# A change to a kernel

A Trainium2 kernel in Tile. Each change is traced through the code before it is run; then its result is given, and at the end why.

## The inputs

From the reference program:

~~~python
kernel_name = 'mk_adj_preln_d4_adj_256_5be0ea'
~~~

The reference program's inputs, by name, type and shape:

~~~text
x: float32 [4096, 256]
adj: int32 [4096, 4096]
L0_gnn_W: float32 [256, 256]
L0_gnn_a: float32 [4, 128]
L1_gnn_W: float32 [256, 256]
L1_gnn_a: float32 [512, 1]
L2_gnn_weights: float32 [4, 256, 64]
L2_gnn_biases: float32 [4, 64]
L2_gnn_phis: float32 [4, 128, 1]
L3_gnn_Wq: float32 [256, 256]
L3_gnn_bq: float32 [256]
L3_gnn_Wk: float32 [256, 256]
L3_gnn_bk: float32 [256]
L3_gnn_Wv: float32 [256, 256]
L3_gnn_bv: float32 [256]
~~~

## The kernel

This version passes the check below. Parts that the changes do not touch are left out, as marked.

~~~python
from contextlib import ExitStack
import concourse.bass as bass
import concourse.tile as tile
from concourse import mybir
from concourse.bass import ts
from concourse.masks import make_identity
from concourse._compat import with_exitstack
F32 = mybir.dt.float32
F16 = mybir.dt.float16
BF16 = mybir.dt.bfloat16
I32 = mybir.dt.int32
AF = mybir.ActivationFunctionType
ALU = mybir.AluOpType
AX = mybir.AxisListType
PSUM = bass.MemoryType.PSUM
DRAM = bass.MemoryType.DRAM
P = 128
D = 256
KC = D // P
IB = 512
SUB = IB // P
JG = 4
EPS = 1e-5
NEG = -(2.0**100)
TO_L3 = 1e4 * 2.0**-100
LAG = 3
U32 = mybir.dt.uint32
F8 = mybir.dt.float8e4
CH = 256
TOPK = 24
CAPS = [
# ... lines 32 to 34 left out
MARK = 8192.0
FAR = -1e30
W = 264
WL = W + TOPK
ORDER = [b for k in range(16) for b in (k, 31 - k)]
FIRST = [31, 30, 29, 28, 0] + [b for k in range(1, 14) for b in (28 - k, k)] + [14]
RING = 36 * 512
AT_ONCE = 8
EARLY = 6
OWN = 2 * D + 12
ROW = OWN + TOPK + 4
RAW = 8
AHEAD = 4
BOUND = 4900.0
class Sparse:
    def __init__(self, ctx, tc, x, adj, out):
        self.ctx, self.tc, self.nc = ctx, tc, tc.nc
        self.x_in, self.adj, self.out = x, adj, out
        self.n = x.shape[0]
        self.nt = self.n // P
    def run(self, w0, a0, w1, a1, w2, b2, phi2, wq, bq, wk, bk, wv, bv):
        tc, nc = self.tc, self.nc
        with ExitStack() as ctx:
            const = self.const = ctx.enter_context(tc.tile_pool(name="s_const", bufs=1))
            self.dram = ctx.enter_context(tc.tile_pool(name="s_dram", bufs=1, space=DRAM))
            self.work = ctx.enter_context(tc.tile_pool(name="s_work", bufs=1))
            nc.scalar.preload_act_table_set("natural_log_exp_and_others")
            E = mybir.EngineType
            with tc.manual_schedule(engines={E.PE, E.DVE, E.Activation, E.SP}):
                self.given = (w1, a1, w2, b2, phi2, wq, bq, wk, bk, wv, bv)
                self.lists(w0, a0)
            return self.layers()
    def constants(self):
        nc, const = self.nc, self.const
        self.ident = const.tile([P, P], F32, name="s_ident")
        make_identity(nc, self.ident)
        self.ident_bf = const.tile([P, P], BF16, name="s_ident_bf")
        nc.vector.tensor_copy(self.ident_bf, self.ident)
        self.mark = const.tile([P, P], BF16, name="s_mark")
        nc.vector.tensor_scalar(self.mark, self.ident, MARK, None, ALU.mult)
        self.below = const.tile([P, P], BF16, name="s_below")
        ones = self.ones = const.tile([P, P], BF16, name="s_ones")
        nc.vector.memset(ones, 1.0)
        nc.vector.memset(self.below, -1.0)
        nc.gpsimd.affine_select(
            out=self.below, in_=self.below, pattern=[[-1, P]], compare_op=ALU.is_ge, fill=0.0,
            base=0, channel_multiplier=1,
        )
        self.eps = const.tile([P, 1], F32, name="s_eps")
        nc.vector.memset(self.eps, EPS)
    def load_w(self, name, w):
        w_sb = self.const.tile([P, KC, D], F32, name=f"s_w_{name}")
        if len(w.shape) == 3:
            for c in range(KC):
                self.nc.sync.dma_start(
                    out=w_sb[:, c, :].rearrange("p (h f) -> p h f", h=4),
                    in_=w[:, ts(c, P), :].rearrange("h p f -> p h f"),
                )
        else:
            self.nc.sync.dma_start(out=w_sb, in_=w.rearrange("(c p) f -> p c f", p=P))
        return w_sb
    def extended(self, name, w, a, H, bias=None):
        nc, const = self.nc, self.const
        per = D // H
        we = const.tile([P, KC, W], F32, name=f"s_we_{name}")
        nc.gpsimd.memset(we[:, :, D:W], 0.0)
        if len(w.shape) == 3:
            for c in range(KC):
# ... lines 103 to 108 left out
        ab = self.work.tile([P, 2, H, per], F32, name=f"s_a_{name}", tag="ab", bufs=2)
# ... lines 110 to 113 left out
        be = None
        rows = [(we[:, c, :]) for c in range(KC)]
        if bias is not None:
            be = const.tile([P, W], F32, name=f"s_be_{name}")
# ... lines 118 to 122 left out
        for i, r in enumerate(rows):
            if i and H == 4:
                yield
            for k, at in ((1, D), (0, D + H)):
                pr = self.work.tile([P, H, per], F32, name=f"s_wa_{name}_{i}_{k}", tag="wa")
# ... lines 128 to 132 left out
    def weights(self):
        nc, const = self.nc, self.const
        w1, a1, w2, b2, phi2, wq, bq, wk, bk, wv, bv = self.given
        second = self.extended("l1", w1, a1, 1)
        next(second)
        yield
        third = self.extended("l2", w2, phi2, 4, bias=b2)
        next(third)
        self.we1, _ = next(second)
        yield
        for made in third:
            yield
        self.we2, self.be2 = made
        self.wq = self.load_w("q", wq)
        self.wkv = const.tile([P, KC, 2 * D], F32, name="s_wkv")
        nc.sync.dma_start(out=self.wkv[:, :, 0:D], in_=wk.rearrange("(c p) f -> p c f", p=P))
        nc.sync.dma_start(out=self.wkv[:, :, D:], in_=wv.rearrange("(c p) f -> p c f", p=P))
        self.bqkv = const.tile([P, 3 * D], F32, name="s_bqkv")
        for k, v in enumerate((bq, bk, bv)):
            nc.sync.dma_start(
                out=self.bqkv[:, ts(k, D)],
                in_=v.rearrange("(o d) -> o d", o=1).partition_broadcast(P),
            )
        yield
    def tables(self):
        nc = self.nc
        self.tab = []
        for l in range(3):
            t = self.dram.tile([self.n + 1, WL if l == 1 else W], F32, name=f"s_tab{l}")
            self.tab.append(t)
        self.tab.append(self.dram.tile([self.n + 1, 2 * D], F32, name="s_tab3"))
        self.placed = self.dram.tile([self.n, ROW], F32, name="s_placed")
        raw = lambda name: self.pool.tile([P, self.n // 4], F32, name=name, tag="raw", bufs=RAW)
        none = raw("s_none")[0:1, : 2 * D]
# ... lines 167 to 175 left out
    def lists(self, w0, a0):
        tc, nc, nt, n = self.tc, self.nc, self.nt, self.n
        self.ok = self.const.tile([P, 8], F32, name="s_ok")
        nc.vector.memset(self.ok, 1.0)
        with ExitStack() as ctx:
            self.pool = ctx.enter_context(tc.tile_pool(name="s_scan", bufs=2))
            self.pacc = ctx.enter_context(tc.tile_pool(name="s_macc", bufs=4, space=PSUM))
            self.pp = ctx.enter_context(tc.tile_pool(name="s_mp", bufs=3, space=PSUM))
            self.pe = ctx.enter_context(tc.tile_pool(name="s_me", bufs=1, space=PSUM))
            self.top = self.pool.tile([P, nt, TOPK], F32, name="s_top", bufs=1)
            self.sums = self.pool.tile([P, nt, 4], F32, name="s_sums", bufs=1)
            self.keep = self.pool.tile([P, nt, ROW], F32, name="s_keep", bufs=1)
            self.ids = self.keep[:, :, OWN:].bitcast(U32)
            self.scan(w0, a0)
    def scan(self, w0, a0):
        nc, nt, n = self.nc, self.nt, self.n
        halves, groups = 2 * nt, nt // 4
        raw, low = {}, {}
        state = {"load": 0, "cast": 0}
        def load(upto):
            while state["load"] < min(upto, 4 * nt):
                q = state["load"]
                raw[q] = self.pool.tile([P, n // 4], I32, name=f"s_raw_{q}", tag="raw", bufs=RAW)
                nc.sync.dma_start(
                    out=raw[q], in_=self.adj[ts(q // 4, P), ts(q % 4, n // 4)]
                )
                state["load"] += 1
        def cast(upto):
            while state["cast"] < min(upto, 4 * nt):
                q = state["cast"]
                r, h = divmod(q, 4)
                if h == 0:
                    low[r] = self.pool.tile([P, n], F8, name=f"s_low_{r}", tag="low", bufs=5)
                nc.scalar.activation(
                    low[r][:, ts(h, n // 4)], raw.pop(q), AF.Copy, saturate=False,
                    accum_out=self.sums[:, r, h : h + 1],
                )
                state["cast"] += 1
        self.ident = self.const.tile([P, P], F32, name="s_ident")
        make_identity(nc, self.ident)
        self.eps = self.const.tile([P, 1], F32, name="s_eps")
        nc.vector.memset(self.eps, EPS)
        xl = lambda g: self.keep[:, 4 * g : 4 * (g + 1), 0:D]
        bring = lambda g: nc.sync.dma_start(
            out=xl(g),
            in_=self.x_in[4 * g * P : 4 * (g + 1) * P, :].rearrange("(t p) d -> p t d", p=P),
        )
        norms, scale = {}, {}
        def stats(g, k):
            if k == 0:
                norms[g] = self.norms_of(self.pool, xl(g), 4, f"t{g}")
            next(norms[g])
        def scaled(g):
            scale[g] = next(norms[g])
        bring(0)
        first = self.extended("l0", w0, a0, 4)
        next(first)
        self.tables()
        load(4)
# ... lines 235 to 237 left out
        for k in range(4):
            stats(0, k)
        next(norms[0])
        scaled(0)
        *_, (self.we0, _) = first
        cast(2)
        self.constants()
        for g in range(1, 3):
            for k in range(4):
                stats(g, k)
            next(norms[g])
            scaled(g)
            cast(2 * g + 2)
        later = self.weights()
        next(later)
        todo = {e: {} for e in ("act", "pe", "dve", "pool")}
        def plan(engine, at, *work):
            todo[engine].setdefault(at, []).extend(work)
        def run(engine, at):
            for work in todo[engine].pop(at, ()):
                work()
        def table(u):
            rn = scale[u // 2]
            h = self.pool.tile([P, 2, D], F32, name=f"s_h_t{u}", tag="h", bufs=2)
            for k in range(2):
                i = 2 * (u % 2) + k
                nc.scalar.activation(
                    h[:, k, :], self.keep[:, 2 * u + k, 0:D], AF.Relu,
                    bias=rn[:, 4 + i : 5 + i], scale=rn[:, i : i + 1],
                )
            yield
            pt = self.pp.tile([P, IB], F32, tag="ps", name=f"s_pt_t{u}")
# ... lines 270 to 273 left out
            ht = self.pool.tile([P, 2, KC, P], F32, name=f"s_ht_t{u}", tag="ht", bufs=2)
# ... lines 275 to 280 left out
            yield
        for u in range(2 * groups):
            stages = table(u)
            step = lambda stages=stages: next(stages)
            for engine, after in (("act", 0), ("pe", 1), ("act", 2), ("pe", 4), ("act", 5)):
                plan(engine, 2 * u + after, step)
        for g in range(3, groups):
            begin = 4 * (g - 3)
            for k in range(4):
                plan("dve", begin + k, lambda g=g, k=k: stats(g, k))
            plan("act", begin + 6, lambda g=g: next(norms[g]))
            plan("dve", begin + 8, lambda g=g: scaled(g))
        for r in range(nt):
            plan("pool", 8 * (r + 1), lambda r=r: self.number(r))
        whole, last = [], 0
        for j in range(nt // 2):
            begin = max(4 * (10 + j), 4 * (4 * j + 4))
            stages = self.early(j)
            step = lambda stages=stages: next(stages)
            plan("pool", begin, step)
            last = max(last + 13 if j else begin + 24, begin + 17)
            plan("dve", last, step)
            for k in range(3):
                plan("dve", last + 2 + k, step)
            for k in range(EARLY + 1):
                plan("pe", last + 6 + 2 * k, step)
            plan("act", last + 2 * EARLY + 8, step)
            whole.append(last + 2 * EARLY + 8)
        counted = 4 * (halves - 7)
        sorting = self.sort()
        plan("pe", counted, lambda: next(sorting))
        plan("dve", counted + 1, lambda: next(sorting))
        placed = 0
        end = max(whole)
        for at in range(end + 1):
            t, s = divmod(at, 4)
            r, half = divmod(t, 2)
            if s == 0:
                g = t - 3
                if 0 <= g < groups:
# ... lines 321 to 325 left out
                    )
                if t + 3 < groups:
                    bring(t + 3)
                if 2 <= t < 7:
                    next(later, None)
            if s in (0, 2):
                load(state["cast"] + RAW)
                cast(2 * t + 4 + min(10, max(0, t - 8)) + s // 2 + 1)
            run("act", at)
            run("pe", at)
            if t < halves:
                if s == 0 and half == 0:
                    cand = self.pool.tile(
                        [P, n // CH, 8], F32, name=f"s_cand_{r}", tag="cand", bufs=2
                    )
                self.marks(r, 4 * half + s, low[r], cand)
                if s == 3 and half == 1:
                    self.merge(r, cand)
            run("dve", at)
            run("pool", at)
            if t > halves - 6 and t not in (halves - 4, halves):
                upto = min(placed + (2 if s % 2 else 1), 12 if t < halves else nt)
                while placed < upto and whole[placed // 2] < at:
                    self.to_place(placed)
                    placed += 1
# ... lines 351 to 354 left out
    def constants(self):
        nc, const, pool = self.nc, self.const, self.pool
        nt, n = self.nt, self.n
        self.ident_bf = const.tile([P, P], BF16, name="s_ident_bf")
        nc.vector.tensor_copy(self.ident_bf, self.ident)
        self.mark = const.tile([P, P], BF16, name="s_mark")
        nc.vector.tensor_scalar(self.mark, self.ident, MARK, None, ALU.mult)
        G = n // IB
        of = [self.ident[:, k : k + 1] for k in range(3)]
        either = pool.tile([P, 2], F32, name="s_either", bufs=1)
        nc.vector.tensor_tensor(either[:, 0:1], of[0], of[1], ALU.add)
        nc.vector.tensor_scalar(either[:, 1:2], of[1], float(CH), None, ALU.mult)
        place = pool.tile([P, 2, CH], F32, name="s_place", bufs=1)
        nc.gpsimd.iota(
            place, pattern=[[0, 2], [-1, CH]], base=CH, channel_multiplier=0,
            allow_small_or_imprecise_dtypes=True,
        )
        places = self.places = const.tile([P, IB], BF16, name="s_places")
        halves = places.rearrange("p (k c) -> p k c", k=2)
        nc.vector.tensor_scalar(place, place, of[0], of[2], ALU.mult, ALU.add)
        nc.vector.tensor_scalar(halves[:, 0, :], place[:, 0, :], either[:, 1:2], None, ALU.add)
        nc.vector.tensor_copy(halves[:, 1, :], place[:, 1, :])
        tall = pool.tile([P, G], F32, name="s_tall", bufs=1)
        nc.gpsimd.iota(
            tall, pattern=[[-IB, G]], base=n - IB, channel_multiplier=0,
            allow_small_or_imprecise_dtypes=True,
        )
        short = pool.tile([P, G], F32, name="s_short", bufs=1)
        nc.vector.tensor_scalar(short, tall, of[2], either[:, 0:1], ALU.mult, ALU.add)
        stands = self.stands = const.tile([P, G, P], BF16, name="s_stands")
        nc.vector.tensor_copy(stands, short.unsqueeze(2).to_broadcast([P, G, P]))
        nc.gpsimd.memset(self.ids, n)
        own = pool.tile([P, nt], F32, name="s_own", bufs=1)
        nc.gpsimd.iota(
            own, pattern=[[P, nt]], base=0, channel_multiplier=1,
            allow_small_or_imprecise_dtypes=True,
        )
        nc.gpsimd.tensor_copy(self.ids[:, :, TOPK], own)
        self.below = const.tile([P, P], BF16, name="s_below")
        ones = self.ones = const.tile([P, P], BF16, name="s_ones")
        nc.gpsimd.memset(ones, 1.0)
        nc.gpsimd.memset(self.below, -1.0)
        nc.gpsimd.affine_select(
            out=self.below, in_=self.below, pattern=[[-1, P]], compare_op=ALU.is_ge, fill=0.0,
            base=0, channel_multiplier=1,
        )
    def marks(self, r, g, lo, cand):
        nc = self.nc
        pt = self.pacc.tile([P, IB], F32, tag="acc", name=f"s_pt_{r}_{g}")
        nc.tensor.matmul(pt, lhsT=self.mark, rhs=lo[:, ts(g, IB)], start=True, stop=False)
        if g == r // SUB:
            nc.tensor.matmul(
                pt[:, ts(r % SUB, P)], lhsT=self.ident_bf, rhs=self.mark, start=False, stop=False
            )
        nc.tensor.matmul(pt, lhsT=self.stands[:, g, :], rhs=self.places, start=False, stop=True)
        for k in range(IB // CH):
            nc.vector.max(out=cand[:, g * (IB // CH) + k, :], in_=pt[:, ts(k, CH)])
    def merge(self, r, cand):
        nc = self.nc
        v = cand.rearrange("p c e -> p (c e)")
        for k in range(TOPK // 8):
            m = self.top[:, r, ts(k, 8)]
            nc.vector.max(out=m, in_=v)
            if k + 1 < TOPK // 8:
                nc.vector.match_replace(out=v, in_to_replace=m, in_values=v, imm_value=0.0)
    def number(self, r):
        nc, n = self.nc, self.n
        ids = self.pool.tile([P, TOPK - 1], F32, name=f"s_ids_{r}", tag="ids")
        self.in_turn(
            nc.gpsimd.tensor_scalar(ids, self.top[:, r, 1:], MARK, MARK + n, ALU.max, ALU.min)
        )
        self.in_turn(
            nc.gpsimd.tensor_scalar(
                self.ids[:, r, 0 : TOPK - 1], ids, -1.0, MARK + n, ALU.mult, ALU.add
            )
        )
    def early(self, j):
        nc, pool = self.nc, self.pool
        E, H = EARLY, 4
        two = self.keep[:, 2 * j : 2 * j + 2, :]
        g = pool.tile([P, 2, E, W], F32, name=f"s_g_{j}", tag="g", bufs=3)
        for u in range(2):
            for k in range(E):
                self.fetched = self.in_turn(
                    self.fetch(g[:, u, k, :], self.tab[0], self.ids[:, 2 * j + u, k : k + 1])
                )
        yield
        most, src, tot = (two[:, :, 2 * D + k * H : 2 * D + (k + 1) * H] for k in range(3))
        e = pool.tile([P, 2, E + 1, H], F32, name=f"s_ee_{j}", tag="ee", bufs=2)
        nc.vector.tensor_tensor(e[:, :, E, :], most, src, ALU.add)
        nc.vector.tensor_tensor(
            e[:, :, :E, :], g[:, :, :, D : D + H],
            src.unsqueeze(2).to_broadcast([P, 2, E, H]), ALU.add,
        )
        nc.vector.scalar_tensor_tensor(e, e, 0.2, e, ALU.mult, ALU.max)
        by_head = e.rearrange("p u k h -> p u h k")
        nc.vector.tensor_reduce(most, by_head, AX.X, ALU.max)
        nc.vector.tensor_tensor(
            by_head, by_head, most.unsqueeze(3).to_broadcast([P, 2, H, E + 1]), ALU.subtract
        )
        p = self.pe.tile([P, 2, E + 1, H], F32, name=f"s_pe_{j}", tag="p", bufs=1)
        nc.scalar.activation(p, e, AF.Exp)
        yield
        nc.vector.tensor_reduce(tot, p.rearrange("p u k h -> p u h k"), AX.X, ALU.add)
        me = pool.tile([P, 2, D], F32, name=f"s_mee_{j}", tag="mee", bufs=2)
        nc.vector.tensor_tensor(
            me.rearrange("p u (h d) -> p u h d", h=H),
            two[:, :, D : 2 * D].rearrange("p u (h d) -> p u h d", h=H),
            p[:, :, E, :].unsqueeze(3).to_broadcast([P, 2, H, D // H]), ALU.mult,
        )
        for u in range(2):
            yield
            v = g[:, u, :, 0:D].rearrange("p k (h d) -> p k h d", h=H)
            nc.vector.tensor_tensor(
                v, v, p[:, u, 0:E, :].unsqueeze(3).to_broadcast([P, E, H, D // H]), ALU.mult
            )
        yield
        acc = self.pp.tile([P, IB], F32, name=f"s_ae_{j}", tag="ps")
        acc = acc.rearrange("p (u d) -> p u d", u=2)
        nc.tensor.matmul(acc, lhsT=self.ident, rhs=me, start=True, stop=False)
        yield
        for k in range(E):
            nc.tensor.matmul(
                acc, lhsT=self.ident, rhs=g[:, :, k, 0:D], start=False, stop=(k == E - 1)
            )
            yield
        nc.scalar.copy(two[:, :, D : 2 * D], acc)
        yield
    def norms_of(self, pool, x, m, name):
        nc = self.nc
        mv = pool.tile([P, m, 2], F32, name=f"s_mv_{name}", tag="mv", bufs=2)
        for k in range(m):
            st = pool.tile([P, 6], F32, name=f"s_st_{name}_{k}", tag="st", bufs=3)
            nc.vector.bn_stats(st, x[:, k, :] if m > 1 else x)
            nc.vector.bn_aggr(mv[:, k, :], st)
            if m > 1:
                yield None
        y = pool.tile([P, 3, m], F32, name=f"s_y_{name}", tag="y", bufs=2)
        nc.scalar.activation(y[:, 0, :], mv[:, :, 1], AF.Ln, bias=self.eps)
        nc.vector.tensor_scalar(y[:, 2, :], mv[:, :, 1], EPS, -0.5, ALU.add, ALU.mult)
        nc.scalar.activation(y[:, 1, :], y[:, 0, :], AF.Exp, scale=-0.5)
        yield None
        nc.vector.tensor_tensor(y[:, 0, :], y[:, 1, :], y[:, 1, :], ALU.mult)
        nc.vector.tensor_tensor(y[:, 0, :], y[:, 0, :], y[:, 2, :], ALU.mult)
        rn = pool.tile([P, 2 * m], F32, name=f"s_rn_{name}", tag="rn", bufs=2)
        nc.vector.scalar_tensor_tensor(
            rn[:, 0:m], y[:, 0, :], 1.5, y[:, 1, :], ALU.add, ALU.mult
        )
        nc.vector.scalar_tensor_tensor(
            rn[:, m:], mv[:, :, 0], -1.0, rn[:, 0:m], ALU.mult, ALU.mult
        )
        yield rn
    def sort(self):
        nc, nt = self.nc, self.nt
        lst = self.pool
        wide = lambda name: lst.tile([P, self.n // 4], F32, name=name, tag="raw", bufs=RAW)
        edges = self.edges = lst.tile([P, nt], F32, name="s_edges", bufs=1)
        nc.vector.tensor_reduce(edges, self.sums, AX.X, ALU.add)
        deg = lst.tile([P, nt], F32, name="s_deg", bufs=1)
        nc.vector.tensor_scalar(deg, edges, -1.0, float(TOPK), ALU.add, ALU.min)
        nc.vector.tensor_scalar(deg, deg, 0.0, None, ALU.max)
        Q = TOPK + 1
        num = lst.tile([P, Q], F32, name="s_num", bufs=1)
# ... lines 518 to 523 left out
        hot = lst.tile([P, Q, nt], BF16, name="s_hot", bufs=1)
# ... lines 525 to 530 left out
        total = [self.pp.tile([P, IB], F32, tag="ps", name=f"s_total{a}") for a, _ in parts]
        rank = [self.pacc.tile([P, IB], F32, tag="acc", name=f"s_rank{a}") for a, _ in parts]
# ... lines 533 to 549 left out
        posf = lst.tile([P, nt], F32, name="s_posf", bufs=1)
        nc.vector.tensor_reduce(posf, place.rearrange("p (q t) -> p t q", q=Q), AX.X, ALU.add)
        self.pos = lst.tile([P, nt], U32, name="s_pos", bufs=1)
# ... lines 553 to 555 left out
    def to_place(self, t):
        nc, tc = self.nc, self.tc
        i = nc.gpsimd.indirect_dma_start(
            out=self.placed[:, :],
            out_offset=bass.IndirectOffsetOnAxis(ap=self.pos[:, t : t + 1], axis=0),
            in_=self.keep[:, t, :], in_offset=None,
        )
        tc.add_manual_dep(
            i.ins, self.fetched.ins.name,
            mybir.DependencyInfo(mybir.DependencyClass.NoSync, mybir.DependencyReason.SCHED_ONLY),
            reason="turn",
        )
        tc.declare_no_dep(i.ins, group="placed", reason="places differ")
        tc.add_to_no_dep_group("placed", i.ins)
        self.sent.append(i.ins)
    def checks(self):
        nc, nt, ok, top, lst = self.nc, self.nt, self.ok, self.top, self.pool
        lim = lst.tile([P, TOPK], F32, name="s_lim", bufs=1)
# ... lines 574 to 577 left out
        over = lst.tile([P, TOPK], F32, name="s_over", bufs=1)
        nc.vector.tensor_tensor(over, self.ran[:, 0:TOPK, nt - 1], lim, ALU.is_le)
        nc.vector.tensor_reduce(ok[:, 3:4], over, AX.X, ALU.min)
        some = lst.tile([P, self.n // 4], F32, name="s_some", tag="raw", bufs=RAW)
        some = some[:, : nt * TOPK].rearrange("p (t k) -> p t k", t=nt)
        nc.vector.tensor_scalar(some, top, MARK, None, ALU.is_gt)
        have = lst.tile([P, nt], F32, name="s_have", bufs=1)
# ... lines 585 to 591 left out
    def reload(self):
        nc, tc, nt, n = self.nc, self.tc, self.nt, self.n
        by_place = self.placed.rearrange("(b p) k -> p b k", p=P)
        near = self.near = self.big.tile([P, nt, 32], U32, name="s_near")
        for a, b in ((0, 2), (nt - 2, nt), (2, nt - 2)):
# ... lines 597 to 600 left out
            if a == 0:
                for i in self.sent:
                    tc.add_manual_dep(
# ... lines 604 to 611 left out
        self.own_f = self.big.tile([P, nt], F32, name="s_own_f")
        nc.vector.tensor_copy(self.own_f, near[:, :, TOPK])
        where = self.big.tile([P, nt], F32, name="s_place_of")
# ... lines 615 to 619 left out
        self.away = self.big.tile([P, nt, TOPK], F32, name="s_away")
# ... lines 621 to 623 left out
    def normed(self, pool, xt, name, into=None):
        stages = self.norms_of(pool, xt, 1, name)
        next(stages)
        yield None
        rn = next(stages)
        h = into
        if h is None:
            h = pool.tile([P, D], F32, name=f"s_h_{name}", tag="h", bufs=2)
        self.nc.scalar.activation(h, xt, AF.Relu, bias=rn[:, 1:2], scale=rn[:, 0:1])
        yield h
    def turned(self, pool, h, name):
        nc = self.nc
        ht = pool.tile([P, KC, P], F32, name=f"s_ht_{name}", tag="ht", bufs=3)
        pt = self.pp.tile([P, IB], F32, tag="ps", name=f"s_pht_{name}")
        for c in range(KC):
            nc.tensor.transpose(pt[:, ts(c, P)], h[:, ts(c, P)], self.ident)
        yield None
        nc.scalar.copy(ht, pt[:, : KC * P].rearrange("p (c r) -> p c r", c=KC))
        yield ht
    def times(self, ht, w, width, name):
        ps = self.pp.tile([P, IB], F32, tag="ps", name=f"s_ps_{name}")
        for c in range(KC):
            self.nc.tensor.matmul(
                ps[:, :width], lhsT=ht[:, c, :], rhs=w[:, c, :],
                start=(c == 0), stop=(c == KC - 1),
            )
        return ps[:, :width]
    def fetch(self, out, table, idx):
        return self.nc.gpsimd.indirect_dma_start(
            out=out, out_offset=None, in_=table[:, :],
            in_offset=bass.IndirectOffsetOnAxis(ap=idx, axis=0),
        )
    def in_turn(self, i):
        self.tc.keep_in_program_order(i)
        return i
    def send(self, table, idx, in_):
        self.nc.gpsimd.indirect_dma_start(
            out=table[:, :], out_offset=bass.IndirectOffsetOnAxis(ap=idx, axis=0),
            in_=in_, in_offset=None,
        )
    def own(self, b):
        return self.near[:, b, TOPK : TOPK + 1]
    def layers(self):
        tc, nc, nt = self.tc, self.nc, self.nt
        with ExitStack() as ctx:
            big = self.big = ctx.enter_context(tc.tile_pool(name="s_big", bufs=1))
            self.pool = ctx.enter_context(tc.tile_pool(name="s_main", bufs=2))
            self.pacc = ctx.enter_context(tc.tile_pool(name="s_pacc", bufs=4, space=PSUM))
            shares = ctx.enter_context(tc.tile_pool(name="s_pe", bufs=1, space=PSUM))
            self.pp = ctx.enter_context(tc.tile_pool(name="s_pp", bufs=3, space=PSUM))
            self.turns = 0
            self.shares = shares.tile([P, IB], F32, name="s_shares")
            rx = big.tile([P, nt, D + WL], F32, name="s_rx")
# ... lines 677 to 681 left out
            self.ring = big.tile([P, RING], F32, name="s_ring")
            self.eself = big.tile([P, nt, 4], F32, name="s_eself")
            self.norms = big.tile([P, 2, nt], F32, name="s_norms")
            self.both = big.tile([P, nt], F32, name="s_both")
# ... lines 686 to 690 left out
    def slots(self, l, b):
        return max(CAPS[b] - EARLY, 0) if l == 0 else CAPS[b]
    def layer(self, l):
        nc, nt, vs = self.nc, self.nt, {}
        wide = (W, WL, W, 2 * D)[l]
        slots = RING // wide
        ring = self.ring[:, : slots * wide].rearrange("p (k w) -> p k w", w=wide)
        order = ORDER if l else FIRST
        todo, held, at = list(order), {}, 0
        made = []
        def fill(i):
            nonlocal at
            while todo and nt - len(todo) <= i + AHEAD:
                j = todo[0]
                K = self.slots(l, j)
# ... lines 706 to 712 left out
                if l == 3:
                    vs[j] = self.pool.tile([P, D], F32, name=f"s_vself_{j}", tag="vself", bufs=5)
# ... lines 715 to 722 left out
        def settle(c, parts=(0, 1)):
            if 0 in parts and c in sums:
                behind[c] = self.settle(l, c, sums.pop(c), made)
                next(behind[c])
            if 1 in parts and c in behind:
                next(behind[c])
        def norm(d):
            if l < 3 and d in behind:
                turning[d] = self.turned(self.pool, next(behind.pop(d)), f"{l + 1}_{d}")
                next(turning[d])
        def product(d):
            if d in turning:
                rows[d] = self.advance(l + 1, d, next(turning.pop(d)), made)
                next(rows[d])
        def third(d):
            if d in rows:
                next(rows.pop(d), None)
            for send in made:
                self.send(*send)
            made.clear()
        S, N = (0, 1) if l == 1 else (2, 3)
# ... lines 744 to 773 left out
    def scores(self, l, b, mine, g):
        nc, pool = self.nc, self.pool
        H = 1 if l == 1 else 4
        K = self.slots(l, b)
        if K == 0:
            return None
        e = pool.tile([P, TOPK, H], F32, name=f"s_e_{l}_{b}", tag="e", bufs=3)
# ... lines 781 to 814 left out
        top = pool.tile([P, H], F32, name=f"s_m_{l}_{b}", tag="m", bufs=3)
# ... lines 816 to 819 left out
        if l == 1:
            p = pool.tile([P, TOPK, H], F32, name=f"s_p_{l}_{b}", tag="p", bufs=2)
# ... lines 822 to 825 left out
    def mutual(self, b, g):
        nc, pool = self.nc, self.pool
        K = CAPS[b]
        eq = pool.tile([P, CAPS[0], TOPK - 1], BF16, name=f"s_eq_{b}", tag="eq", bufs=1)
# ... lines 830 to 832 left out
        has = pool.tile([P, CAPS[0]], F32, name=f"s_has_{b}", tag="has", bufs=1)
# ... lines 834 to 838 left out
    def weigh(self, l, b, me, g, p):
        nc, pool = self.nc, self.pool
        H = 1 if l == 1 else 4
        K = self.slots(l, b)
        tot = pool.tile([P, H], F32, name=f"s_t_{l}_{b}", tag="t", bufs=3)
        if K == 0:
            nc.vector.reciprocal(tot, self.before[b])
            mev = pool.tile([P, D], F32, name=f"s_me_{l}_{b}", tag="me", bufs=4)
# ... lines 847 to 851 left out
        else:
            by_head = p[:, : K + 1, :].rearrange("p k h -> p h k")
            if l == 0:
                was = pool.tile([P, H], F32, name=f"s_was_{b}", tag="was", bufs=2)
# ... lines 856 to 865 left out
        both = self.pacc.tile([P, 2, D], F32, tag="acc", name=f"s_acc_{l}_{b}")
# ... lines 867 to 880 left out
        else:
            mev = pool.tile([P, D], F32, name=f"s_me_{l}_{b}", tag="me", bufs=4)
# ... lines 883 to 913 left out
    def settle(self, l, b, acc, made):
        nc, pool = self.nc, self.pool
        xt = self.x[b]
        if l == 0:
            ex = pool.tile([P, D], F32, name=f"s_ex_{b}", tag="ex", bufs=2)
# ... lines 919 to 921 left out
        if l == 3:
            y = pool.tile([P, D], F32, name=f"s_out_{b}", tag="out", bufs=3)
# ... lines 924 to 936 left out
    def advance(self, l, b, ht, made):
# ... lines 938 to 953 left out
        else:
# ... lines 955 to 957 left out
            kv = pool.tile([P, 2 * D], F32, name=f"s_kv_{b}", tag="kv", bufs=3)
# ... lines 959 to 963 left out
            qk = pool.tile([P, 4, 64], F32, name=f"s_qk_{b}", tag="qk", bufs=2)
# ... lines 965 to 969 left out
            for k, v in ((0, q), (1, kv[:, 0:D])):
                junk = pool.tile([P, D], F32, name=f"s_sq_{b}_{k}", tag="sq", bufs=1)
# ... lines 972 to 974 left out
    def verdict(self):
# ... lines 976 to 978 left out
        nm = pool.tile([P, 2], F32, name="s_nm")
        nc.vector.tensor_reduce(nm, self.norms, AX.X, ALU.max)
        low = pool.tile([P, 1], F32, name="s_okmin")
        nc.vector.tensor_reduce(low, ok, AX.X, ALU.min)
        tr = self.pp.tile([P, IB], F32, tag="ps", name="s_tr")
        for k, v in enumerate((nm[:, 0:1], nm[:, 1:2], low)):
            nc.tensor.transpose(tr[0:1, ts(k, P)], v, self.ident)
        r = pool.tile([1, 4], F32, name="s_r")
# ... lines 987 to 993 left out
        bad = pool.tile([1, 1], I32, name="s_bad")
        nc.vector.tensor_scalar(bad, r[:, 0:1], -1.0, 1.0, ALU.mult, ALU.add)
        return nc.values_load(bad[0:1, 0:1], min_val=0, max_val=1)
class Net:
    def __init__(self, ctx, tc, x, adj, out):
# ... lines 999 to 1001 left out
        self.nt = self.n // P
        self.nb = self.n // IB
        const = ctx.enter_context(tc.tile_pool(name="const", bufs=1))
        self.const = const
        self.big = ctx.enter_context(tc.tile_pool(name="big", bufs=1))
        self.dram = ctx.enter_context(tc.tile_pool(name="dram", bufs=1, space=DRAM))
        self.pacc = ctx.enter_context(tc.tile_pool(name="pacc", bufs=4, space=PSUM))
        self.pp = ctx.enter_context(tc.tile_pool(name="pp", bufs=4, space=PSUM))
        self.ident = const.tile([P, P], F32, name="ident")
        make_identity(nc, self.ident)
        self.ident_bf = const.tile([P, P], BF16, name="ident_bf")
        nc.vector.tensor_copy(self.ident_bf, self.ident)
        self.ident_h = const.tile([P, P], F16, name="ident_h")
        nc.vector.tensor_copy(self.ident_h, self.ident)
        self.off_diag = const.tile([P, P], BF16, name="off_diag")
        nc.vector.tensor_scalar(self.off_diag, self.ident, -1.0, 1.0, ALU.mult, ALU.add)
        self.sel = const.tile([8, 8, P], F32, name="sel")
# ... lines 1019 to 1021 left out
        self.x = self.big.tile([P, self.nt, D], F32, name="x_sb")
# ... lines 1023 to 1027 left out
        self.mask = self.dram.tile([self.n, self.n], BF16, name="mask_d")
        self.mask_t = self.dram.tile([self.n, self.n], BF16, name="mask_t_d")
        self.load_masks(adj)
    def psum(self, name):
        return self.pp.tile([P, IB], F32, tag="ps", name=name)
    def load_masks(self, adj):
        nc, tc = self.nc, self.tc
        per = 8
        with tc.tile_pool(name="mload", bufs=2) as pool:
            for b in range(self.nb):
                cols = pool.tile([P, self.nt, IB], BF16, name=f"mcols_{b}", tag="mcols")
                for s in range(SUB):
                    it = b * SUB + s
                    raw = pool.tile([P, self.n], I32, name=f"adj_{it}", tag="adj")
                    nc.sync.dma_start(out=raw, in_=adj[ts(it, P), :])
                    row = pool.tile([P, self.n], BF16, name=f"mrow_{it}", tag="mrow")
                    nc.vector.tensor_scalar(row, raw, 0.0, NEG, ALU.is_equal, ALU.mult)
                    nc.sync.dma_start(out=self.mask[ts(it, P), :], in_=row)
                    for j0 in range(0, self.nt, per):
                        k = min(per, self.nt - j0)
                        pt = self.pp.tile([P, per, P], BF16, tag="ps", name=f"mt_{it}_{j0}")
# ... lines 1049 to 1057 left out
    def norm_stats(self, pool, name):
        nc, nt = self.nc, self.nt
        mv = pool.tile([P, nt, 2], F32, name=f"mv_{name}")
        for t in range(nt):
            st = pool.tile([P, 6], F32, name=f"st_{name}_{t}", tag="st", bufs=4)
            nc.vector.bn_stats(st, self.x[:, t, :])
            nc.vector.bn_aggr(mv[:, t, :], st)
        std = pool.tile([P, nt], F32, name=f"std_{name}")
        nc.vector.tensor_scalar(std, mv[:, :, 1], EPS, None, ALU.add)
        nc.scalar.activation(std, std, AF.Sqrt)
        rstd = pool.tile([P, nt], F32, name=f"rstd_{name}")
        nc.vector.reciprocal(rstd, std)
        nmr = pool.tile([P, nt], F32, name=f"nmr_{name}")
        nc.vector.scalar_tensor_tensor(nmr, mv[:, :, 0], -1.0, rstd, ALU.mult, ALU.mult)
        return rstd, nmr
    def h_chunk(self, pool, rstd, nmr, g, name, into=None):
        nc = self.nc
        hs = []
        for s in range(SUB):
            t = g * SUB + s
            if into is None:
                h = pool.tile([P, D], F32, name=f"h_{name}_{t}", tag="h", bufs=2 * SUB)
# ... lines 1080 to 1085 left out
        ht = pool.tile([P, KC, IB], F32, name=f"ht_{name}_{g}", tag="ht", bufs=2)
# ... lines 1087 to 1092 left out
    def times(self, ht, w, s, name):
        ps = self.psum(name)
        for c in range(KC):
            self.nc.tensor.matmul(
                ps[:, :D], lhsT=ht[:, c, ts(s, P)], rhs=w[:, c, :],
                start=(c == 0), stop=(c == KC - 1),
            )
        return ps[:, :D]
    def rows(self, pool, cols, b, k, name):
        nc = self.nc
        pt = self.psum(f"prow_{name}_{b}")
        for s in range(SUB):
            nc.tensor.transpose(pt[:k, ts(s, P)], cols[:, b * SUB + s, :], self.ident)
        r = pool.tile([8, IB], F32, name=f"row_{name}_{b}", tag="rows", bufs=2)
        nc.vector.tensor_copy(r[:k, :], pt[:k, :])
        return r
    def spread(self, dst, r, k, c, name):
        ps = self.psum(name)
        self.nc.tensor.matmul(ps, lhsT=self.sel[:k, c, :], rhs=r[:k, :], start=True, stop=True)
        self.nc.scalar.copy(dst, ps)
    def finish(self, pool, acc, b, name, elu=False, store=False):
        nc = self.nc
        tr = []
        for h in range(4):
            a = pool.tile([65, IB], F32, name=f"fa_{name}_{b}_{h}", tag="fa", bufs=4)
            nc.scalar.copy(a, acc[h][:65, :])
            tr.append(a)
        for s in range(SUB):
# ... lines 1121 to 1125 left out
            rec = pool.tile([P, 4], F32, name=f"rec_{name}_{t}", tag="rec", bufs=2)
            nc.vector.reciprocal(rec, pv[:, :, 64])
            o = pool.tile([P, 4, 64], F32, name=f"o_{name}_{t}", tag="o", bufs=2)
# ... lines 1129 to 1133 left out
            if elu:
                e = pool.tile([P, D], F32, name=f"e_{name}_{t}", tag="e", bufs=2)
# ... lines 1136 to 1146 left out
    def graph_attention(self, name, w, a, heads, slope, bias=None, elu=False, loops=False):
        nc, tc, nt, n = self.nc, self.tc, self.nt, self.n
        H = heads
        per = D // H
        with ExitStack() as ctx:
            keep = ctx.enter_context(tc.tile_pool(name=f"keep_{name}", bufs=1))
            vals = self.big.tile([P, nt, 260], F32, tag="vals", name=f"vals_{name}")
            src = keep.tile([P, nt, H], F32, name=f"src_{name}")
            dst = keep.tile([P, nt, H], F32, name=f"dst_{name}")
            top = keep.tile([P, nt, H], F32, name=f"top_{name}")
# ... lines 1157 to 1161 left out
            with tc.tile_pool(name=f"max_{name}", bufs=1) as mp:
                drow = mp.tile([P, H, n], F32, name=f"drow_{name}")
                with tc.tile_pool(name=f"prep_{name}", bufs=1) as pool:
                    w_sb = pool.tile([P, KC, D], F32, name=f"w_{name}")
# ... lines 1166 to 1173 left out
                    a_sb = pool.tile([P, 2, H, per], F32, name=f"a_{name}")
# ... lines 1175 to 1178 left out
                    if bias is not None:
                        b_sb = pool.tile([P, 4, 64], F32, name=f"b_{name}")
                        nc.sync.dma_start(out=b_sb, in_=bias.partition_broadcast(P))
                    rstd, nmr = self.norm_stats(pool, name)
                    for g in range(self.nb):
# ... lines 1184 to 1186 left out
                        for s in range(SUB):
# ... lines 1188 to 1196 left out
                            else:
                                wt = pool.tile([P, D], F32, name=f"wt_{name}_{t}", tag="wt", bufs=3)
# ... lines 1199 to 1203 left out
                            for k, to in ((0, src), (1, dst)):
                                pr = pool.tile(
# ... lines 1206 to 1212 left out
                for t in range(nt):
                    m = mp.tile([P, n], BF16, name=f"m_{name}_{t}", tag="m", bufs=2)
# ... lines 1215 to 1219 left out
                    for h in range(H):
                        junk = mp.tile([P, n], BF16, name=f"junk_{name}_{t}_{h}", tag="junk")
# ... lines 1222 to 1225 left out
            z = keep.tile([P, nt, H], F32, name=f"z_{name}")
            nc.vector.tensor_tensor(z, src, top, ALU.add)
            nc.vector.scalar_tensor_tensor(z, z, slope, z, ALU.mult, ALU.max)
            ab = keep.tile([P, nt, 2 * H], F32, name=f"ab_{name}")
# ... lines 1230 to 1233 left out
            dst_hi = keep.tile([P, nt, H], F32, name=f"dst_hi_{name}")
            nc.vector.tensor_scalar(dst_hi, dst, 1.0 - slope, None, ALU.mult)
            dst_lo = keep.tile([P, nt, H], F32, name=f"dst_lo_{name}")
            nc.vector.tensor_scalar(dst_lo, dst, slope, None, ALU.mult)
            pool = ctx.enter_context(tc.tile_pool(name=f"main_{name}", bufs=1))
            for b in range(self.nb):
                r = self.rows(pool, ab, b, 2 * H, f"ab{name}")
                abb = []
                for h in range(H):
                    u = pool.tile([P, 2, IB], F32, name=f"abb_{name}_{b}_{h}", tag="abb", bufs=2 * H)
# ... lines 1244 to 1246 left out
                acc = [
                    self.pacc.tile([P, IB], F32, tag="acc", name=f"acc_{name}_{b}_{k}")
                    for k in range(4)
                ]
                for j0 in range(0, nt, JG):
                    m = pool.tile([P, JG, IB], BF16, name=f"mt_{name}_{b}_{j0}", tag="mt", bufs=3)
# ... lines 1253 to 1258 left out
                    for j in range(j0, j0 + JG):
# ... lines 1260 to 1263 left out
                        e = pool.tile([P, H, IB], F32, name=f"e_{name}_{b}_{j}", tag="sc", bufs=3)
# ... lines 1265 to 1272 left out
                        for h in range(H):
                            p = pool.tile([P, IB], F32, name=f"p_{name}_{b}_{j}_{h}", tag="p", bufs=4)
# ... lines 1275 to 1289 left out
                else:
                    for s in range(SUB):
                        t = b * SUB + s
                        rec = pool.tile([P, 1], F32, name=f"rec_{name}_{t}", tag="rec", bufs=2)
# ... lines 1294 to 1298 left out
    def dot_attention(self, wq, bq, wk, bk, wv, bv):
        nc, tc, nt, n, nb = self.nc, self.tc, self.nt, self.n, self.nb
        scale = 1.0 / 8.0
        with ExitStack() as ctx:
            keep = ctx.enter_context(tc.tile_pool(name="keep_l3", bufs=1))
            vals = self.big.tile([P, nt, 260], F32, tag="vals", name="vals_l3")
            v4 = vals.rearrange("p t (h d) -> p t h d", h=4)
            nc.gpsimd.memset(v4[:, :, :, 64:65], 1.0)
            qt = keep.tile([P, KC, n], F32, name="qt")
            kt = keep.tile([P, KC, n], F32, name="kt")
            neg_max = keep.tile([P, nt, 4], F32, name="neg_max")
            with tc.tile_pool(name="prep_l3", bufs=1) as pool:
                ws = []
                for k, w in (("q", wq), ("k", wk), ("v", wv)):
                    w_sb = pool.tile([P, KC, D], F32, name=f"w{k}_sb")
                    nc.sync.dma_start(out=w_sb, in_=w.rearrange("(c p) f -> p c f", p=P))
                    ws.append(w_sb)
                qk_bias = pool.tile([P, 2, KC], F32, name="qk_bias")
# ... lines 1317 to 1319 left out
                bv_sb = pool.tile([P, 4, 64], F32, name="bv_sb")
# ... lines 1321 to 1344 left out
            alone = [keep.tile([P, 4, IB], F32, name=f"alone_{k}") for k in range(2)]
# ... lines 1346 to 1349 left out
            def heads_of(b):
                u = alone[b % 2]
                for h in range(4):
                    r = (h % 2) * 64
                    nc.scalar.copy(u[r : r + 64, h, :], qt[r : r + 64, h // 2, ts(b, IB)])
                return u
            with tc.tile_pool(name="max_l3", bufs=2) as pool:
                tops = pool.tile([P, nt * 4, nb], F32, name="tops", bufs=1)
                for t in range(nt):
                    raw = pool.tile([P, n], BF16, name=f"m_l3_{t}", tag="m")
                    nc.sync.dma_start(out=raw, in_=self.mask_t[ts(t, P), :])
                    m = pool.tile([P, n], F16, name=f"mh_l3_{t}", tag="mh")
# ... lines 1362 to 1364 left out
                    for h in range(4):
                        for g in range(nb):
# ... lines 1367 to 1371 left out
                            junk = pool.tile([P, IB], F16, name=f"junk_l3_{t}_{h}_{g}", tag="junk")
# ... lines 1373 to 1380 left out
            pool = ctx.enter_context(tc.tile_pool(name="main_l3", bufs=1))
            for b in range(nb):
                q = heads_of(b)
                r = self.rows(pool, neg_max, b, 4, "nm")
                nmb = pool.tile([P, 4, IB], F32, name=f"nmb_{b}", tag="nmb")
                for h in range(4):
                    self.spread(nmb[:, h, :], r, 4, h, f"pnm_{b}_{h}")
                acc = [
                    self.pacc.tile([P, IB], F32, tag="acc", name=f"acc_l3_{b}_{k}")
# ... lines 1390 to 1392 left out
                def weigh():
                    j, h, p = waiting.pop(0)
                    nc.tensor.matmul(
                        acc[h][:65, :], lhsT=v4[:, j, h, :], rhs=p,
                        start=(j == 0), stop=(j == nt - 1),
                    )
                for j0 in range(0, nt, JG):
                    raw = pool.tile([P, JG, IB], BF16, name=f"mt_l3_{b}_{j0}", tag="mt", bufs=2)
# ... lines 1401 to 1406 left out
                    m = pool.tile([P, JG, IB], F16, name=f"mth_l3_{b}_{j0}", tag="mth", bufs=2)
                    nc.vector.tensor_scalar(m, raw, TO_L3, None, ALU.mult)
                    for j in range(j0, j0 + JG):
                        for h in range(4):
# ... lines 1411 to 1418 left out
                            e = pool.tile([P, IB], F32, name=f"e_l3_{b}_{j}_{h}", tag="sc", bufs=3)
                            nc.vector.tensor_tensor(e, ps, nmb[:, h, :], ALU.add)
                            p = pool.tile([P, IB], F32, name=f"p_l3_{b}_{j}_{h}", tag="p", bufs=LAG + 2)
# ... lines 1422 to 1445 left out
_INS = [
# ... lines 1447 to 1450 left out
def kernel(**inputs):
# ... lines 1452 to 1458 left out
    for name in _INS:
        a = _np.ascontiguousarray(inputs[name])
        arrays[f"in_{name}_dram"] = a
        args.append(
            nc.dram_tensor(
# ... lines 1464 to 1466 left out
    args.append(
        nc.dram_tensor(
# ... lines 1469 to 1476 left out
~~~

## The check

Each version is built for the chip and then run in the instruction-level simulator with its race detector on. The run must end, and the outputs must be finite and agree with the reference within bounds. A version can fail by a data race, a semaphore race, a deadlock, NaN or inf, wrong values, a read of memory that it has not written, or a refusal by the build. The simulator fills memory that was never written with NaN and refuses most reads of bytes that still belong to an earlier tile. Tile gives a tile its slot at its first write; tiles of one tag take their slots in the order in which the code first writes them, while other ready work may be reordered; a deadlock over slots is found when the kernel is built. The race detector takes semaphore waits and drains, with what follows from them, as order. Queue order serves between TensorE's matmuls and transposes, except in the row-tile case below; on another engine it does not order a compute instruction's write after an earlier compute instruction's read, whatever the distance. It also counts as data races, when nothing orders them, two engines on one PSUM bank and 32-partition quadrant, reads included; two matmuls from different row tiles of one tiling mode into one bank and quadrant; and two Pool instructions in which different Q7 cores both read or both write the same 16 partitions, the cores being counted from each operand's start partition. A wait on an engine's compute instruction covers its earlier compute instructions. Most reads of SBUF or PSUM bytes last written under another tensor's name are refused, padding included.

## Change 1, to the kernel above

~~~diff
--- before.py
+++ after.py
@@ -82,6 +82,10 @@
         )
         self.eps = const.tile([P, 1], F32, name="s_eps")
         nc.vector.memset(self.eps, EPS)
+        self.over = self.const.tile([P, 1], F32, name="s_over_mark")
+        nc.vector.memset(self.over, -MARK)
+        self.none = self.const.tile([P, 1], F32, name="s_none_n")
+        nc.vector.memset(self.none, float(n))
     def load_w(self, name, w):
         w_sb = self.const.tile([P, KC, D], F32, name=f"s_w_{name}")
         if len(w.shape) == 3:
@@ -215,6 +219,10 @@
         make_identity(nc, self.ident)
         self.eps = self.const.tile([P, 1], F32, name="s_eps")
         nc.vector.memset(self.eps, EPS)
+        self.over = self.const.tile([P, 1], F32, name="s_over_mark")
+        nc.vector.memset(self.over, -MARK)
+        self.none = self.const.tile([P, 1], F32, name="s_none_n")
+        nc.vector.memset(self.none, float(n))
         xl = lambda g: self.keep[:, 4 * g : 4 * (g + 1), 0:D]
         bring = lambda g: nc.sync.dma_start(
             out=xl(g),
@@ -235,19 +243,13 @@
         bring(1)
         load(RAW - 2)
         bring(2)
+        self.constants()
         for k in range(4):
             stats(0, k)
         next(norms[0])
         scaled(0)
+        cast(2)
         *_, (self.we0, _) = first
-        cast(2)
-        self.constants()
-        for g in range(1, 3):
-            for k in range(4):
-                stats(g, k)
-            next(norms[g])
-            scaled(g)
-            cast(2 * g + 2)
         later = self.weights()
         next(later)
         todo = {e: {} for e in ("act", "pe", "dve", "pool")}
@@ -284,17 +286,18 @@
             step = lambda stages=stages: next(stages)
             for engine, after in (("act", 0), ("pe", 1), ("act", 2), ("pe", 4), ("act", 5)):
                 plan(engine, 2 * u + after, step)
-        for g in range(3, groups):
-            begin = 4 * (g - 3)
+        for g in range(1, groups):
+            begin = 0 if g == 1 else 2 if g == 2 else 4 * (g - 3) + 2
+            slow = g > 2
             for k in range(4):
-                plan("dve", begin + k, lambda g=g, k=k: stats(g, k))
-            plan("act", begin + 6, lambda g=g: next(norms[g]))
-            plan("dve", begin + 8, lambda g=g: scaled(g))
+                plan("dve", begin + k * (g > 1), lambda g=g, k=k: stats(g, k))
+            plan("act", begin + (6 if slow else 4 if g == 2 else 1), lambda g=g: next(norms[g]))
+            plan("dve", begin + (8 if slow else 5 if g == 2 else 2), lambda g=g: scaled(g))
         for r in range(nt):
-            plan("pool", 8 * (r + 1), lambda r=r: self.number(r))
+            plan("act", 8 * (r + 1) + 2, lambda r=r: self.number(r))
         whole, last = [], 0
         for j in range(nt // 2):
-            begin = max(4 * (10 + j), 4 * (4 * j + 4))
+            begin = max(4 * (10 + j), 16 * (j + 1) + 3)
             stages = self.early(j)
             step = lambda stages=stages: next(stages)
             plan("pool", begin, step)
@@ -343,7 +346,7 @@
                     self.merge(r, cand)
             run("dve", at)
             run("pool", at)
-            if t > halves - 6 and t not in (halves - 4, halves):
+            if t > halves - 6 and not nt // 2 * 16 <= at < nt // 2 * 16 + 4:
                 upto = min(placed + (2 if s % 2 else 1), 12 if t < halves else nt)
                 while placed < upto and whole[placed // 2] < at:
                     self.to_place(placed)
@@ -419,14 +422,10 @@
                 nc.vector.match_replace(out=v, in_to_replace=m, in_values=v, imm_value=0.0)
     def number(self, r):
         nc, n = self.nc, self.n
-        ids = self.pool.tile([P, TOPK - 1], F32, name=f"s_ids_{r}", tag="ids")
-        self.in_turn(
-            nc.gpsimd.tensor_scalar(ids, self.top[:, r, 1:], MARK, MARK + n, ALU.max, ALU.min)
-        )
-        self.in_turn(
-            nc.gpsimd.tensor_scalar(
-                self.ids[:, r, 0 : TOPK - 1], ids, -1.0, MARK + n, ALU.mult, ALU.add
-            )
+        a = self.pool.tile([P, TOPK - 1], F32, name=f"s_ids_{r}", tag="ids")
+        nc.scalar.activation(a, self.top[:, r, 1:], AF.Relu, bias=self.over)
+        nc.scalar.activation(
+            self.ids[:, r, 0 : TOPK - 1], a, AF.Relu, bias=self.none, scale=-1.0
         )
     def early(self, j):
         nc, pool = self.nc, self.pool
~~~

### Trace

1. The diff, hunk by hunk.
- First `constants`: adds `self.over` and `self.none`, using `n`.
- `scan`: two [P,1] F32 const tiles, memset on DVE to -8192 and n.
- Prologue: `self.constants()` moves before `stats(0, k)`, `cast(2)` moves before the drain of `first`, and the loop doing stats, norms, scaled and cast for g = 1, 2 goes.
- Plans: g = 1, 2 join the planned loop. The begin of g > 2 moves by 2. Tags touched: "mv" (bufs 2), "y" (2), "rn" (2), "st" (3).
- `number` goes from pool at 8(r+1) to act at 8(r+1)+2; `early` begins at max(4(10+j), 16(j+1)+3).
- The placing window becomes `not nt // 2 * 16 <= at < nt // 2 * 16 + 4`.
- `number` body: two ScalarE Relu activations replace two Pool `tensor_scalar`.

2. Does `float(n)` in the first `constants` raise a NameError? `n` is not bound there. The class defines `constants` a second time, with `nt, n = self.nt, self.n`, and the later definition is the one called. The first body is dead. In `scan`, `n` is bound by `nc, nt, n = ...`. Closed.

3. Does the moved `self.constants()` read something not yet made? It reads `self.ident` (made earlier in `scan`) and writes `self.ids`, a view of columns OWN onward of `keep`. `bring` writes columns 0:D only, so the bytes are disjoint. Its pool tiles have bufs=1 and names of their own. Closed by `xl = lambda g: self.keep[:, 4 * g : 4 * (g + 1), 0:D]`.

4. Casts and loads: before the loop, `cast(2)` leaves cast = 2 and six loads are out. At at=0, `load(2 + 8)` asks for q = 6..9. With `s_none` and `s_far` that makes 12 raw tiles over 8 slots, so four must be released: `s_none` and `s_far` (their writers and users are in `tables`, partly left out) and raw 0 and 1, both read by casts already issued. Then `cast(0+4+0+0+1)` casts 2, 3, 4, so low[0] is whole before `marks(0, 0)`. At at=2, `cast(6)`. For t=2, s=0 the target is 9, so low[1] (q = 4..7) is whole by at=8. Closed.

5. Is `scale[g]` set before `table` reads it? table(u) starts in act at 2u. g=1: stats all at dve 0, norms at act 1, scaled at dve 2; u=2 starts at 4. g=2: begin 2, stats at 2..5, norms at act 6, scaled at dve 7; u=4 starts at 8. g=3: begin 2, stats at 2..5, norms at act 8, scaled at 10; u=6 starts at 12. g=4: begin 6, stats at 6..9, norms at act 12, scaled at 14; u=8 starts at 16. In general scaled is at 4g-2 and use at 4g. Each generator gets four stats nexts, one norm next and one scaled next, in that order. No KeyError.

6. Do the two slots of "mv" still suffice? `mv = pool.tile([P, m, 2], ..., tag="mv", bufs=2)` is first written by `bn_aggr(mv[:, 0, :], st)` in `stats(g, 0)`. It is last read in `scaled(g)`, by `scalar_tensor_tensor(rn[:, m:], mv[:, :, 0], ...)`. Both are on VectorE.
- mv_t0: prologue only, finished there.
- mv_t1: first write dve 0, last read dve 2.
- mv_t2: first write dve 2, last read dve 7. It takes t0's slot.
- mv_t3: first write dve 2, last read dve 10. The list at dve 2 is filled in order of g: scaled(1), stats(2,0), stats(3,0). So t1 is read out first and its slot goes to t3.
- mv_t4: begin = 4*(4-3)+2 = 6, first write dve 6. At that point t2 and t3 hold both slots; t2's last read is at dve 7 and t3's at dve 10.

7. Can mv_t4 get a slot some other way? The first write of mv_t4 must wait for `scaled(2)`, emitted at at=7. `scan` runs under `tc.manual_schedule(engines={E.PE, E.DVE, E.Activation, E.SP})`, so VectorE instructions stay as written. The at=6 `bn_aggr` then stands ahead of the at=7 read that would free its slot. VectorE is strict FIFO, as the Trainium skill's ScalarE/VectorE queue notes state. The norm step of g=2 at act 6 comes before `run("dve", 6)`, but it only emits Ln, one VectorE `tensor_scalar` and Exp; the read of `mv[:, :, 0]` comes one `next` later. nt is 32 (ORDER names 0..31), so groups = 8 and g=4 exists. This is a cycle over a slot.

8. Was the old plan free of it? Old: g=3 from dve 0, scaled at 8; g=4 from dve 4, scaled at 12; g=5 from dve 8, listed after scaled(3). Groups 0 to 2 finished before the loop. Never more than two were live. The new steady state is also exact: g+2 begins at 4g-2, after scaled(g) in the same list. Only g=2 breaks it: its scaled is at 7, whereas g=4 begins at 6.

9. "rn": rn_t2 at dve 7 needs rn_t0, whose readers are at act 0 and 2. rn_t3 at 10 needs rn_t1, read at act 4 and 6. Both are earlier. "y": y_t2 at act 6 takes the slot of y_t0, finished; y_t3 at act 8 takes y_t1's, read by dve 2. Closed.

10. `number` on ScalarE: a = relu(top - 8192), then relu(n - a). For a key at or below MARK this gives n; otherwise n + MARK - top, floored at 0. The old clamp gives the same, and the integers are small and exact in fp32. The operands are SBUF, the biases are [P,1] columns written by memset before the loop, and the output is U32 as before. merge(r) is at 8r+7 and number at 8r+10. early(j) begins at 16j+19 or later, after number(2j+1) at 16j+18. For j=15: 258 then 259. Closed.

11. Placing: the window 256..259 is skipped; at t = 60, formerly skipped, places are capped at 12 and gated by `whole[placed // 2] < at`. `self.pos` comes from `sort`, partly left out, so it is not judged.

12. Ranking: the mv slot cycle is certain from the printed plan, and it is met while the kernel is built, before any data runs. Nothing else found fails. The forecast is a deadlock over the "mv" slots: stats(4, 0) at step 6 against scaled(2) at step 7.

Verdict before the run: it deadlocks (chance of passing: 5 in 100).

### Result

The version deadlocked.

~~~text
DeadlockException: Deadlock detected!
Tile s_mv_t4_364 (needed by I-367, InstBNStatsAggregate from kernel.py::488) is waiting for a slot of tag 'mv' of pool 's_scan' (bufs=2); all of that tag's slots are held by s_mv_t2_273, s_mv_t3_277.
Tile s_raw_17_513 (needed by I-514, InstDMACopy from kernel.py::203) is waiting for a slot of tag 'raw' of pool 's_scan' (bufs=8); all of that tag's slots are held by s_raw_10_251, s_raw_11_253, s_raw_12_255, s_raw_13_298, s_raw_14_341, s_raw_15_415, s_raw_16_459, s_raw_9_208.
If the tiles on a line above must be live at the same time, raise bufs= for their tag or give some of them another tag.
  line 1471, in kernel: with _tile.TileContext(nc) as tc:
~~~

## Trying a fix

Steps 6 and 7 found this: s_mv_t4 waits at step 6 while s_mv_t2 and s_mv_t3 hold both slots. The s_raw_17 line is the same stall seen from the load queue. The repair must plan `scaled(2)` at step 6, listed before `stats(4, 0)`; no tile is added.

~~~diff
--- before.py
+++ after.py
@@ -293,5 +293,5 @@
                 plan("dve", begin + k * (g > 1), lambda g=g, k=k: stats(g, k))
             plan("act", begin + (6 if slow else 4 if g == 2 else 1), lambda g=g: next(norms[g]))
-            plan("dve", begin + (8 if slow else 5 if g == 2 else 2), lambda g=g: scaled(g))
+            plan("dve", begin + (8 if slow else 4 if g == 2 else 2), lambda g=g: scaled(g))
         for r in range(nt):
             plan("act", 8 * (r + 1) + 2, lambda r=r: self.number(r))
~~~

Group 2 has its norm step at act 6, which runs before dve 6, and plans are added in order of g, so `scaled(2)` reads s_mv_t2 ahead of the first write of s_mv_t4. Slots of "rn" and "y" stay free in time: rn_t0 is last read at act 2. No space is added. The remaining risk is a fault hidden behind the deadlock, in the moved numbering or placing steps; passing is likely. Chance of passing: 85 in 100.

The patched version passed the check.

The run confirms that `scaled(2)` at dve 6 clears both waits of the message; the patched version was not run on a chip. The patch cures the fault with no added tile. It gives up the step between the Exp of group 2's norm step at act 6 and the VectorE reads of its result. The try says that the repair must plan `scaled(2)` at step 6, but by the plan another would do: starting group 2 at dve 0 puts its norm step at act 4 and `scaled(2)` at dve 5, before `stats(4, 0)`. That was not run. No run tested the numbering or placing hunks alone.

## Why change 1 failed

The deciding rule comes from the code and the message: a tile takes its slot at its first write, and under `tc.manual_schedule`, which names DVE, a later VectorE read cannot move ahead of that write to free the slot.

In the earlier passing kernel groups 1 and 2 finished before the loop, and from group 3 on, group g+2 began at the same dve step as `scaled(g)`, after it in the list, so two slots sufficed.

On a chip. The build stops while the instructions are being ordered, so no program exists and nothing reaches a chip.

The trace in hindsight. Steps 6 and 7 decided it, and both hold. The message confirms the waiting tile, the instruction kind and both holders.

Step 4's release of `s_none` rested on `tables`, partly left out. Step 11 left `self.pos` unjudged because `sort` is partly left out. Step 7's reading that `manual_schedule` keeps the written order rested on the call itself, and the result agrees.

The patched version passes with two `mv` slots. That settles in the check the doubts over the `rn` and `y` slots (at the build), the ScalarE `number`, the later `early` and the changed placing window, taken together.

To carry over. When a change moves prologue work into planned steps under a manual schedule, list for each tag the step of its first write and of its last read, and count the tiles live at each step of the start-up, in the order in which the step lists its work, not just in the steady state.
